# A change to a kernel

A Trainium2 kernel in Tile for eight cores. Each change is traced through the code before it is run; then its result is given, and at the end why.

## The inputs

From the reference program:

~~~python
kernel_name = 'mk_pixart_resid_d2_seqx_r8_27b010'
~~~

The reference program's inputs, by name, type and shape, before any split over the cores:

~~~text
x: bfloat16 [16, 128, 128]
ctx_1024: bfloat16 [16, 128, 128]
condB_tau: bfloat16 [16]
fside_BxS2_0: bfloat16 [16, 128]
L0_xcond_Wq: bfloat16 [128, 128]
L0_xcond_bq: bfloat16 [128]
L0_xcond_Wk: bfloat16 [128, 128]
L0_xcond_bk: bfloat16 [128]
L0_xcond_Wv: bfloat16 [128, 128]
L0_xcond_bv: bfloat16 [128]
L0_xcond_Wo: bfloat16 [128, 128]
L0_xcond_bo: bfloat16 [128]
L0_ffn_Wg: bfloat16 [128, 8]
L0_ffn_W1: bfloat16 [8, 128, 512]
L0_ffn_b1: bfloat16 [8, 512]
L0_ffn_W2: bfloat16 [8, 512, 128]
L0_ffn_b2: bfloat16 [8, 128]
L1_xcond_Wq: bfloat16 [128, 128]
L1_xcond_bq: bfloat16 [128]
L1_xcond_Wk: bfloat16 [128, 128]
L1_xcond_bk: bfloat16 [128]
L1_xcond_Wv: bfloat16 [128, 128]
L1_xcond_bv: bfloat16 [128]
L1_xcond_Wo: bfloat16 [128, 128]
L1_xcond_bo: bfloat16 [128]
L1_ffn_Wg: bfloat16 [128, 8]
L1_ffn_bg: bfloat16 [8]
L1_ffn_W1: bfloat16 [8, 128, 512]
L1_ffn_b1: bfloat16 [8, 512]
L1_ffn_W2: bfloat16 [8, 512, 128]
L1_ffn_b2: bfloat16 [8, 128]
~~~

## The kernel

This version passes the check below.

~~~python
import numpy as np
import ml_dtypes
import concourse.bass as bass
import concourse.tile as tile
from concourse import mybir
from concourse.replica_groups import get_cc_xor_peer_info
BF = mybir.dt.bfloat16
F32 = mybir.dt.float32
I32 = mybir.dt.int32
ACT = mybir.ActivationFunctionType
ALU = mybir.AluOpType
AX = mybir.AxisListType
B8 = ("core_a", "core_b", "hbm")
E = 8
POOL_RS = ("m10", "m11")
SQ8 = 1.0 / float(np.sqrt(8.0))
def input_shard_spec():
    return {
        "x": (B8, None, None),
        "ctx_1024": (B8, None, None),
        "condB_tau": (B8,),
        "fside_BxS2_0": (B8, None),
    }
class Bank:
    def __init__(self, kind, shape, dt, name):
        self.kind, self.shape, self.dt, self.name = kind, shape, dt, name
        self.left, self.slot, self.end, self._t = 0, None, 0.0, None
    def __getitem__(self, i):
        return self._t[i]
class Op:
    def __init__(self, eng, dur, fn, deps, banks, bonus):
        self.eng, self.dur, self.fn, self.deps, self.banks, self.bonus = eng, dur, fn, deps, banks, bonus
        self.users, self.level, self.start, self.end, self.alts, self.rows = [], 0.0, None, None, [], 128
class Order:
    OUT = {"pe": 190.0, "act": 150.0, "dve": 140.0, "pool": 160.0, "dma": 0.0}
    SAME = {"pe": 0.0, "act": 130.0, "dve": 120.0, "pool": 60.0}
    def __init__(self, kinds, name="b"):
        self.name = name
        self.ops, self.last, self.readers, self.kinds = [], {}, {}, kinds
        self.n, self.given = 0, set()
        self.bonus = None
    def bank(self, kind, shape, dt=F32):
        self.n += 1
        return Bank(kind, shape, dt, f"{self.name}{kind}{self.n}")
    def ready(self, key, t):
        o = Op("dma", 0.0, None, [], [], 0.0)
        o.start = o.end = t
        self.last.setdefault(key, []).append(o)
    def op(self, eng, dur, fn, r=(), w=(), banks=(), alts=()):
        deps = []
        for k in list(r) + list(w):
            deps += self.last.get(k, [])
        for k in w:
            deps += self.readers.get(k, [])
        o = Op(eng, dur, fn, list(dict.fromkeys(deps)), list(banks), self.bonus)
        o.alts = list(alts)
        for d in o.deps:
            d.users.append(o)
        for k in r:
            assert k in self.last or k in self.given, k
            self.readers.setdefault(k, []).append(o)
        for k in w:
            self.last.setdefault(k, []).append(o)
            self.readers[k] = []
        for b in banks:
            b.left += 1
        self.ops.append(o)
        return o
    def order(self):
        seen, stack = set(), [(o, False) for o in self.ops]
        while stack:
            o, back = stack.pop()
            if back:
                o.lead = o.bonus if o.bonus is not None else max([u.lead for u in o.users], default=0.0)
                o.level = o.dur + max([u.level + (self.SAME[o.eng] if u.eng == o.eng else self.OUT[o.eng]) for u in o.users], default=0.0)
            elif id(o) not in seen:
                seen.add(id(o))
                stack.append((o, True))
                stack += [(u, False) for u in o.users if id(u) not in seen]
        for o in self.ops:
            o.level += o.lead
        free = {"pe": 0.0, "act": 1500.0, "dve": 800.0, "pool": 5500.0}
        slots = {k: [0.0] * n for k, n in self.kinds.items()}
        todo, done, rows = list(self.ops), [], 128
        while todo:
            cand = []
            for o in todo:
                if any(d.end is None for d in o.deps):
                    continue
                bank_t = 0.0
                for k in slots:
                    need = sum(b.slot is None and b.kind == k for b in o.banks)
                    if need:
                        bank_t = max(bank_t, (sorted(s for s in slots[k] if s is not None) + [1e18] * need)[need - 1])
                if bank_t >= 1e18:
                    continue
                pickd = None
                for eng, dur, fn in [(o.eng, o.dur, o.fn)] + o.alts:
                    t = max(free[eng], bank_t)
                    if eng == "pe" and o.rows != rows:
                        dur += 109.0
                    if eng == "pe" and t < 5000.0:
                        dur *= 1.7
                    for d in o.deps:
                        t = max(t, d.end + (self.SAME[eng] if d.eng == eng else self.OUT[d.eng]))
                    if pickd is None or t + dur < pickd[0] + pickd[2]:
                        pickd = (t, eng, dur, fn)
                cand.append((pickd, o))
            assert cand, "no instruction can be ordered"
            first = min(cand, key=lambda c: c[0][0])
            near = [c for c in cand if c[0][1] == first[0][1] and c[0][0] <= first[0][0] + 20.0]
            (t, eng, dur, fn), o = max(near, key=lambda c: c[1].level)
            for b in o.banks:
                if b.slot is None:
                    b.slot = min((s, i) for i, s in enumerate(slots[b.kind]) if s is not None)[1]
                    slots[b.kind][b.slot] = None
            rows = o.rows if eng == "pe" else rows
            o.eng, o.dur, o.fn, o.start, o.end = eng, dur, fn, t, t + dur
            free[eng] = o.end
            for b in o.banks:
                b.left -= 1
                b.end = max(b.end, o.end + self.OUT[eng])
                if b.left == 0:
                    slots[b.kind][b.slot] = b.end
            todo.remove(o)
            done.append(o)
        return done
    def as_recorded(self):
        free = {k: list(range(n)) for k, n in self.kinds.items()}
        for o in self.ops:
            for b in o.banks:
                if b.slot is None:
                    b.slot = free[b.kind].pop(0)
                b.left -= 1
                if b.left == 0:
                    free[b.kind].append(b.slot)
        return self.ops
    def keep_busy(self, done, fn, start, share):
        res, end = [], start
        for o in done:
            if o.eng == "pe":
                stop = end + (o.start - 40.0 - end) * share
                while True:
                    dur = 107.0 if end < 5000.0 else 56.0
                    if end + dur > stop:
                        break
                    f = Op("pe", dur, fn, [], [], 0.0)
                    f.start, f.end = end, end + dur
                    res.append(f)
                    end += dur
                end = max(end, o.end)
            res.append(o)
        return res
def mmc(n):
    return max(25.0, 0.495 * n + 2.5)
def dps(n, ptr=0):
    return (62 + n) * 1.04 + 60 * ptr
def dsb(n, ptr=0):
    return (66 + n) * 1.04 + 60 * ptr
def aps(n, ptr=0):
    return (61 + n) * 0.833 + 93 * ptr
def asb(n, ptr=0):
    return (112 + n) * 0.833 + 93 * ptr
def kernel(tc, ins, outs):
    nc = tc.nc
    out = outs[0]
    pe, dve, act, pool, sp = nc.tensor, nc.vector, nc.scalar, nc.gpsimd, nc.sync
    tab = np.zeros((128, 132), np.float32)
    tab[:, 0:128] = np.eye(128)
    for p in range(128):
        tab[p, 128 + (p % 32) // 8] = 1.0
    tab_d = nc.inline_tensor(tab.astype(ml_dtypes.bfloat16), name="tab")
    KINDS = {"h": 4, "m": 3}
    BASE = {"h": 0, "m": 4, "fill": 7}
    S = Order(KINDS)
    with (
        tc.sbuf_pool(name="w", bufs=1) as wp,
        tc.psum_pool(name="ps", bufs=1) as ps,
        tc.tile_pool(name="dr", bufs=1, space=bass.MemoryType.DRAM) as dp,
        nc.allow_non_contiguous_dma(reason="small bias and per-key tables"),
    ):
        cnt = [0]
        kept, replay, scratch, mark = {}, {}, [], [False]
        def T(shape, dt=BF):
            key = (tuple(shape), dt)
            if key in replay and replay[key]:
                return replay[key].pop(0)
            cnt[0] += 1
            t = wp.tile(shape, dt, name=f"t{cnt[0]}")
            kept.setdefault(key, []).append(t)
            if mark[0]:
                scratch.append(t)
            return t
        hw_t, sw_t, q_t, hw_done = [190.0], [1500.0], [0.0], []
        def load(eng, key, out_, in_, nbytes):
            eng.dma_start(out=out_, in_=in_)
            x = max(7.0, nbytes / 340.0)
            if eng is pool:
                issue = sw_t[0]
                sw_t[0] += 520.0
            else:
                issue = hw_t[0]
                if len(hw_done) >= 8:
                    issue = max(issue, hw_done[-8])
                hw_t[0] = issue + 364.0
            st = max(issue + 1000.0, q_t[0])
            q_t[0] = st + x
            if eng is not pool:
                hw_done.append(st + x + 900.0)
            S.ready(key, st + x + 900.0)
        zero = T([128, 128])
        dve.memset(zero[:], 0.0)
        act.preload_act_table_set("natural_log_exp_and_others")
        KB = 1024
        x0, ctx, tabt = T([128, 2, 128]), T([128, 2, 128]), T([128, 132])
        ident = tabt[:, 0:128]
        WN = ("k", "q", "v", "o")
        wraw = [T([128, 4, 128]) for l in range(2)]
        tau, dlt, rows, dltb = T([128, 2]), T([128, 2]), T([128, 6, 128]), T([128, 2, 128])
        dve.memset(rows[:], 0.0)
        w1, wb, w2, wgr, wgb, b2 = {}, {}, {}, {}, {}, {}
        for l in range(2):
            w1[l], wb[l], w2[l] = T([128, E, 512]), T([128, E, 512]), T([128, E, 4, 128])
            wgr[l], wgb[l], b2[l] = T([128, E]), T([128, E]), T([128, 128])
            dve.memset(wgb[l][96:128], 0.0)
            dve.memset(wgr[l][96:128], 0.0)
            dve.memset(b2[l][:], 0.0)
        load(sp, "x0", x0[:], ins["x"].rearrange("b s d -> s b d"), 64 * KB)
        load(act, "ctx", ctx[:], ins["ctx_1024"].rearrange("b s d -> s b d"), 64 * KB)
        load(sp, "tab", tabt[:], tab_d[:], 33 * KB)
        load(act, "wr0k", wraw[0][:, 0, :], ins["L0_xcond_Wk"][:], 32 * KB)
        load(sp, "tau", tau[:], ins["condB_tau"][:].unsqueeze(0).to_broadcast([128, 2]), 4 * KB)
        load(act, "wr0q", wraw[0][:, 1, :], ins["L0_xcond_Wq"][:], 32 * KB)
        load(sp, "wr0v", wraw[0][:, 2, :], ins["L0_xcond_Wv"][:], 32 * KB)
        load(sp, "dlt", dlt[:], ins["fside_BxS2_0"].rearrange("b s -> s b"), 30 * KB)
        for i, n in enumerate(("bq", "bv", "bo")):
            load(pool, f"{n}0", rows[0:1, i, :], ins[f"L0_xcond_{n}"][:].unsqueeze(0), 256)
        load(sp, "wr0o", wraw[0][:, 3, :], ins["L0_xcond_Wo"][:], 32 * KB)
        for l in range(2):
            load(sp, f"b1{l}", w1[l][127:128], ins[f"L{l}_ffn_b1"][:].unsqueeze(0), 8 * KB)
            load(sp, f"wgr{l}", wgr[l][0:127, :], ins[f"L{l}_ffn_Wg"][0:127, :], 2 * KB)
            load(sp, f"wgb{l}", wgb[l][0:127, :], ins[f"L{l}_ffn_Wg"][127:128, :].to_broadcast([127, E]), 2 * KB)
            if l == 1:
                load(sp, "wgr1", wgr[1][127:128, :], ins["L1_ffn_bg"][:].unsqueeze(0), 16)
            if l == 1:
                load(sp, "dltb", dltb[:], ins["fside_BxS2_0"].rearrange("b s -> (b s)").unsqueeze(0).to_broadcast([128, 256]).rearrange("p (b s) -> p b s", b=2), 64 * KB)
            load(pool if l == 0 else sp, f"b2{l}", b2[l][0:E], ins[f"L{l}_ffn_b2"][:], 2 * KB)
            for h in range(2):
                es = slice(4 * h, 4 * h + 4)
                load(sp, f"w1{l}{h}", w1[l][0:127, es, :], ins[f"L{l}_ffn_W1"][es, 0:127].rearrange("e d f -> d e f"), 508 * KB)
                load(sp, f"wb{l}{h}", wb[l][0:127, es, :], ins[f"L{l}_ffn_W1"][es, 127:128, :].rearrange("e d f -> d e f").to_broadcast([127, 4, 512]), 508 * KB)
                load(sp, f"w2{l}{h}", w2[l][:, es], ins[f"L{l}_ffn_W2"][es].rearrange("e (p c) d -> p e c d", c=4), 512 * KB)
            if l == 0:
                for i, n in enumerate(WN):
                    load(sp, f"wr1{n}", wraw[1][:, i, :], ins[f"L1_xcond_W{n}"][:], 32 * KB)
                for i, n in enumerate(("bq", "bv", "bo")):
                    load(sp, f"{n}1", rows[0:1, 3 + i, :], ins[f"L1_xcond_{n}"][:].unsqueeze(0), 256)
        ones = T([128, 128])
        epst = T([128, 1], F32)
        dve.memset(ones[:], 0.0)
        dve.memset(ones[0:1], 1.0)
        dve.memset(epst[:], 1e-5)
        half = T([128, 1], F32)
        dve.memset(half[:], -0.5)
        xnm, gbs = {}, {}
        for l in range(2):
            for t in range(2):
                xnm[l, t] = T([128, 128])
                dve.memset(xnm[l, t][:, 127:128], 1.0)
                gbs[l, t] = T([128, 128])
                pool.memset(gbs[l, t][:, E:128], 0.0)
        dltb_s, exact_bufs = None, None
        def evac(dst, src, n, half, **k):
            S.op("dve", dps(n // 2 if half else n), lambda: dve.tensor_copy(dst, src()), alts=[("act", aps(n), lambda: act.copy(dst, src()))], **k)
        exps = []
        def layernorm(tag, xk, xt, xn, w):
            st, mv, lv, rs, xnT = T([128, 6], F32), T([128, 2], F32), T([128, 1], F32), T([128, 1], F32), T([128, 128])
            S.op("dve", 202, lambda: dve.bn_stats(st[:], xt), r=xk, w=[tag + "st"])
            S.op("dve", 75, lambda: dve.bn_aggr(mv[:], st[:]), r=[tag + "st"], w=[tag + "mv"])
            if tag in POOL_RS:
                S.op("dve", 70, lambda: dve.tensor_scalar(lv[:], mv[:, 1:2], 1e-5, None, ALU.add), r=[tag + "mv"], w=[tag + "lv"])
                S.op("pool", 505, lambda: pool.tensor_tensor(rs[:], lv[:], half[:], ALU.pow), r=[tag + "lv"], w=[tag + "rs"])
            else:
                exps.append(S.op("act", 188, lambda: act.activation(lv[:], mv[:, 1:2], ACT.Ln, bias=epst[:]), r=[tag + "mv"], w=[tag + "lv"]))
                exps.append(S.op("act", 94, lambda: act.activation(rs[:], lv[:], ACT.Exp, scale=-0.5), r=[tag + "lv"], w=[tag + "rs"]))
            S.op("dve", 256, lambda: dve.tensor_scalar(xn[:, 0:w], xt[:, 0:w], mv[:, 0:1], rs[:], ALU.subtract, ALU.mult), r=xk + [tag + "rs"], w=[tag + "xn"])
            p = S.bank("m", [128, 128], BF)
            S.op("pe", mmc(128), lambda: pe.transpose(p[:], xn[:], ident), r=[tag + "xn", "tab"], w=[tag + "p"], banks=[p])
            evac(xnT[:], lambda: p[:], 128, 1, r=[tag + "p"], w=[tag + "xnT"], banks=[p])
            return tag + "xnT", xnT
        tau_s, mtau, ed = T([128, 2], F32), T([128, 2, 4], F32), T([128, 2], F32)
        S.op("dve", 70, lambda: dve.tensor_scalar(tau_s[:], tau[:], SQ8, None, ALU.mult), r=["tau"], w=["tau_s"])
        for b in range(2):
            S.op("dve", 131, lambda b=b: dve.tensor_scalar(mtau[:, b, :], tabt[:, 128:132], tau_s[:, b : b + 1], None, ALU.mult), r=["tau_s", "tab"], w=[f"mtau{b}"])
        exps.append(S.op("act", 95, lambda: act.activation(ed[:], dlt[:], ACT.Exp, scale=SQ8), r=["dlt"], w=["ed"]))
        NOK = 66
        off, okt, edlim = T([128, NOK], F32), T([128, NOK]), T([128, 2], F32)
        S.op("pool", 177, lambda: pool.tensor_scalar(edlim[:], ed[:], 1e-13, 1e13, ALU.max, ALU.min), r=["ed"], w=["edlim"])
        S.op("pool", 146, lambda: pool.tensor_tensor(off[:, 64:66], edlim[:], ed[:], ALU.subtract), r=["edlim", "ed"], w=["off"])
        ctxT = T([128, 256])
        p_ctx = S.bank("m", [128, 256], BF)
        for b in range(2):
            S.op("pe", mmc(128), lambda b=b: pe.transpose(p_ctx[:, 128 * b : 128 * b + 128], ctx[:, b, :], ident), r=["ctx", "tab"], w=["ctxp"], banks=[p_ctx])
        evac(ctxT[:], lambda: p_ctx[:], 256, 1, r=["ctxp"], w=["ctxT"], banks=[p_ctx])
        wT = [T([128, 4, 128]) for l in range(2)]
        kz = T([128, 2, 2, 4, 128])
        vA = T([128, 2, 2, 16, 9])
        for l in range(2):
            S.op("dve", 100, lambda l=l: dve.tensor_copy(vA[:, l, :, :, 8], ed[:].unsqueeze(2).to_broadcast([128, 2, 16])), r=["ed"], w=[f"va{l}o"])
        def attn_weights(l):
            S.bonus = None
            for i, n in enumerate(WN):
                p = S.bank("m", [128, 128], BF)
                S.op("pe", mmc(128), lambda p=p, i=i: pe.transpose(p[:], wraw[l][:, i, :], ident), r=[f"wr{l}{n}", "tab"], w=[f"wtp{l}{n}"], banks=[p])
                evac(wT[l][:, i, :], lambda p=p: p[:], 128, 1, r=[f"wtp{l}{n}"], w=[f"wt{l}{n}"], banks=[p])
        def keys_values(l, exact=False):
            for b in range(2):
                p = S.bank("m", [128, 128])
                if not exact:
                    S.op("pe", mmc(128), lambda p=p, b=b: pe.matmul(p[:], wT[l][:, 0, :], ctxT[:, 128 * b : 128 * b + 128], start=True, stop=True), r=[f"wt{l}k", "ctxT"], w=[f"kp{l}{b}"], banks=[p])
                    def by_act(p=p, b=b):
                        for j in range(4):
                            act.activation(kz[:, l, b, j, :], p[:], ACT.Copy, scale=mtau[:, b, j : j + 1])
                    S.op("dve", 602, lambda p=p, b=b: dve.tensor_tensor(kz[:, l, b], p[:].unsqueeze(1).to_broadcast([128, 4, 128]), mtau[:, b, :].unsqueeze(2).to_broadcast([128, 4, 128]), ALU.mult), r=[f"kp{l}{b}", f"mtau{b}"], w=[f"kz{l}{b}"], banks=[p], alts=[("act", 4 * aps(128, 1), by_act)])
                pv = S.bank("m", [128, 128])
                def vmm(pv=pv, b=b):
                    pe.matmul(pv[:], ones[:], rows[:, 3 * l + 1, :], start=True, stop=False)
                    pe.matmul(pv[:], ctxT[:, 128 * b : 128 * b + 128], wT[l][:, 2, :], start=False, stop=True)
                S.op("pe", 2 * mmc(128), vmm, r=[f"wt{l}v", "ctxT", f"bv{l}"], w=[f"vp{l}{b}"], banks=[pv])
                if exact:
                    S.op("act", 251, lambda pv=pv, b=b: act.copy(vA[:, l, b, :, 0:8], pv[:].rearrange("k (h e) -> k h e", e=8)), r=[f"vp{l}{b}"], w=[f"va{l}{b}"], banks=[pv])
                    continue
                S.op("act", 251, lambda pv=pv, b=b: act.activation(vA[:, l, b, :, 0:8], pv[:].rearrange("k (h e) -> k h e", e=8), ACT.Copy, scale=ed[:, b : b + 1]), r=[f"vp{l}{b}", "ed"], w=[f"va{l}{b}"], banks=[pv])
        LEAD = 1500.0
        def attention(l, b, xk, xin, xout, xok, exact=False):
            tag, mark[0] = f"a{l}{b}", True
            S.bonus = LEAD * (1 - b)
            xn = T([128, 128])
            nk, xnT = layernorm(tag, xk, xin, xn, 128)
            q = S.bank("m", [128, 128])
            S.op("pe", mmc(128), lambda: pe.matmul(q[:], rows[:, 3 * l, :], ones[:], start=True, stop=False), r=[f"bq{l}"], w=[tag + "q0"], banks=[q])
            S.op("pe", mmc(128), lambda: pe.matmul(q[:], wT[l][:, 1, :], xnT[:], start=False, stop=True), r=[f"wt{l}q", nk, tag + "q0"], w=[tag + "q"], banks=[q])
            qT, pT = T([128, 128]), T([128, 4, 4, 128])
            evac(qT[:], lambda: q[:], 128, 0, r=[tag + "q"], w=[tag + "qT"], banks=[q])
            scs = [S.bank("h", [128, 4, 128]) for g in range(4)]
            o = S.bank("m", [128, 16, 9])
            def score(gs):
                for j in range(4):
                    for g in gs:
                        r = slice(32 * g, 32 * g + 32)
                        kk = kz[r, l, b, j, :]
                        pe.matmul(scs[g][:, j, :], qT[r, :] if exact else kk, kk if exact else qT[r, :], start=True, stop=True, skip_group_check=True)
            for gs in ((0, 1), (2, 3)):
                S.op("pe", 8 * 58, lambda gs=gs: score(gs), r=[tag + "qT", f"kz{l}{b}"], w=[f"{tag}s{g}" for g in gs], banks=[scs[g] for g in gs]).rows = 32
            for g in range(4):
                if exact:
                    raw, cen, mx, ex = exact_bufs[g % 2]
                    S.op("dve", 600, lambda g=g, raw=raw: dve.tensor_tensor(raw[:], scs[g][:], dltb_s[:, b : b + 1, :].to_broadcast([128, 4, 128]), ALU.add), r=[f"{tag}s{g}", "dltb_s"], w=[f"{tag}raw{g}"], banks=[scs[g]])
                    S.op("dve", 600, lambda raw=raw, mx=mx: dve.reduce_max(mx[:], raw[:], axis=AX.X), r=[f"{tag}raw{g}"], w=[f"{tag}mx{g}"])
                    S.op("dve", 600, lambda raw=raw, cen=cen, mx=mx: dve.tensor_tensor(cen[:], raw[:], mx[:].unsqueeze(2).to_broadcast([128, 4, 128]), ALU.subtract), r=[f"{tag}raw{g}", f"{tag}mx{g}"], w=[f"{tag}cen{g}"])
                    exps.append(S.op("act", 478, lambda cen=cen, ex=ex: act.activation(ex[:], cen[:], ACT.Exp), r=[f"{tag}cen{g}"], w=[f"{tag}ex{g}"]))
                    tp = S.bank("m", [128, 4, 128], BF)
                    def flip(tp=tp, ex=ex):
                        for j in range(4):
                            pe.transpose(tp[:, j, :], ex[:, j, :], ident)
                    S.op("pe", 4 * 66, flip, r=[f"{tag}ex{g}"], w=[f"{tag}tp{g}"], banks=[tp])
                    S.op("act", 478, lambda g=g, tp=tp: act.copy(pT[:, g], tp[:]), r=[f"{tag}tp{g}"], w=[f"{tag}p{g}"], banks=[tp])
                else:
                    exps.append(S.op("act", 478, lambda g=g: act.activation(pT[:, g], scs[g][:], ACT.Exp), r=[f"{tag}s{g}"], w=[f"{tag}p{g}"], banks=[scs[g]]))
            for g in range(4):
                def pv(g=g):
                    for j in range(4):
                        h = 4 * g + j
                        pe.matmul(o[:, h, :], pT[:, g, j, :], vA[:, l, b, h, :], start=True, stop=True, skip_group_check=True)
                S.op("pe", 4 * 35, pv, r=[f"{tag}p{g}", f"va{l}{b}", f"va{l}o"], w=[tag + "o"], banks=[o])
            rd, ao, aoT = T([128, 16, 1], F32), T([128, 16, 8]), T([128, 128])
            S.op("dve", 165, lambda: dve.reciprocal(rd[:], o[:, :, 8:9]), r=[tag + "o"], w=[tag + "rd"], banks=[o])
            if not exact:
                lim, at = T([128, 16], F32), 16 * (2 * l + b)
                S.op("pool", 212, lambda: pool.tensor_scalar(lim[:], rd[:, :, 0], 1e-30, 1e15, ALU.max, ALU.min), r=[tag + "rd"], w=[tag + "lim"])
                S.op("pool", 176, lambda: pool.tensor_tensor(off[:, at : at + 16], lim[:], rd[:, :, 0], ALU.subtract), r=[tag + "lim", tag + "rd"], w=["off"])
            S.op("dve", 202, lambda: dve.tensor_tensor(ao[:], o[:, :, 0:8], rd[:].to_broadcast([128, 16, 8]), ALU.mult), r=[tag + "o", tag + "rd"], w=[tag + "ao"], banks=[o])
            p = S.bank("m", [128, 128], BF)
            S.op("pe", mmc(128), lambda: pe.transpose(p[:], ao[:].rearrange("q h e -> q (h e)"), ident), r=[tag + "ao"], w=[tag + "aop"], banks=[p])
            evac(aoT[:], lambda: p[:], 128, 1, r=[tag + "aop"], w=[tag + "aoT"], banks=[p])
            r = S.bank("m", [128, 128])
            S.op("pe", mmc(128), lambda: pe.matmul(r[:], ones[:], rows[:, 3 * l + 2, :], start=True, stop=False), r=[f"bo{l}", tag + "ao"], w=[tag + "r0"], banks=[r])
            S.op("pe", mmc(128), lambda: pe.matmul(r[:], aoT[:], wT[l][:, 3, :], start=False, stop=True), r=[tag + "aoT", f"wt{l}o", tag + "r0"], w=[tag + "r"], banks=[r])
            S.op("dve", 202, lambda: dve.tensor_tensor(xout, r[:], xin, ALU.add), r=[tag + "r"] + xk, w=[xok], banks=[r])
            mark[0] = False
        wg = {}
        def expert_weights(l):
            S.bonus = None
            for e in range(E):
                def sub(eng, e=e):
                    eng.tensor_tensor(w1[l][0:127, e], w1[l][0:127, e], wb[l][0:127, e], ALU.subtract)
                S.op("pool", 1105, lambda f=sub: f(pool), r=[f"w1{l}{e // 4}", f"wb{l}{e // 4}"], w=[f"we{l}{e}"], alts=[("dve", dsb(256), lambda f=sub: f(dve))] if l == 0 else [])
            wgf = T([128, E], F32)
            wg[l] = T([128, 2, E])
            S.op("pool", 155, lambda: pool.tensor_tensor(wgf[:], wgr[l][:], wgb[l][:], ALU.subtract), r=[f"wgr{l}", f"wgb{l}"], w=[f"wgf{l}"])
            S.op("pool", 130, lambda: pool.tensor_copy(wg[l][:, 0, :], wgf[:]), r=[f"wgf{l}"], w=[f"wgh{l}"])
            S.op("pool", 155, lambda: pool.tensor_tensor(wg[l][:, 1, :], wgf[:], wg[l][:, 0, :], ALU.subtract), r=[f"wgf{l}", f"wgh{l}"], w=[f"wg{l}"])
        def moe(l, t, xk, xin, xout, xok):
            tag, mark[0] = f"m{l}{t}", True
            S.bonus = LEAD * (1 - t)
            nk, xnT = layernorm(tag, xk, xin, xnm[l, t], 127)
            lg = S.bank("m", [128, E])
            def router():
                pe.matmul(lg[:], xnT[:], wg[l][:, 0, :], start=True, stop=False)
                pe.matmul(lg[:], xnT[:], wg[l][:, 1, :], start=False, stop=True)
            S.op("pe", 50, router, r=[nk, f"wg{l}"], w=[tag + "lg"], banks=[lg])
            top, sm, z, u, g0, gat = T([128, 8], F32), T([128, 1], F32), T([128, E], F32), T([128, E], F32), T([128, E], F32), T([128, E], F32)
            gb, gT = gbs[l, t], T([128, 128])
            S.op("dve", 73, lambda: dve.max(top[:], lg[:]), r=[tag + "lg"], w=[tag + "top"], banks=[lg])
            S.op("dve", 69, lambda: dve.tensor_tensor(sm[:], top[:, 0:1], top[:, 1:2], ALU.add), r=[tag + "top"], w=[tag + "sm"])
            S.op("dve", 133, lambda: dve.tensor_scalar(z[:], lg[:], top[:, 1:2], None, ALU.max), r=[tag + "top", tag + "lg"], w=[tag + "z"], banks=[lg])
            if l == 0:
                exps.append(S.op("act", 193, lambda: act.activation(u[:], z[:], ACT.Exp, scale=-2.0, bias=sm[:]), r=[tag + "z", tag + "sm"], w=[tag + "u"]))
                u1 = T([128, E], F32)
                S.op("dve", 73, lambda: dve.tensor_scalar(u1[:], u[:], 1.0, 1e30, ALU.add, ALU.min), r=[tag + "u"], w=[tag + "u1"])
                S.op("dve", 119, lambda: dve.reciprocal(g0[:], u1[:]), r=[tag + "u1"], w=[tag + "g0"])
            else:
                sm2 = T([128, 1], F32)
                S.op("dve", 69, lambda: dve.tensor_scalar(sm2[:], sm[:], -0.5, None, ALU.mult), r=[tag + "sm"], w=[tag + "sm2"])
                S.op("act", 193, lambda: act.activation(u[:], z[:], ACT.Tanh, bias=sm2[:]), r=[tag + "z", tag + "sm2", "gelu"], w=[tag + "u"])
                S.op("dve", 73, lambda: dve.tensor_scalar(g0[:], u[:], 0.5, 0.5, ALU.mult, ALU.add), r=[tag + "u"], w=[tag + "g0"])
            S.op("dve", 138, lambda: dve.scalar_tensor_tensor(gat[:], lg[:], top[:, 1:2], g0[:], ALU.is_ge, ALU.mult), r=[tag + "lg", tag + "top", tag + "g0"], w=[tag + "gat"], banks=[lg])
            w1v = w1[l][:].rearrange("d e (p c) -> d e c p", c=4)
            prev = [xk, xin]
            for e in range(E):
                h = S.bank("h", [128, 4, 128])
                hT = T([128, 4, 128])
                he, ye = f"{tag}h{e}", f"{tag}y{e}"
                def up(h=h, e=e):
                    for c in range(4):
                        pe.matmul(h[:, c, :], w1v[:, e, c, :], xnT[:], start=True, stop=True, skip_group_check=True)
                S.op("pe", 4 * mmc(128), up, r=[nk, f"we{l}{e}", f"b1{l}"], w=[he], banks=[h])
                if l == 1:
                    S.op("act", 478, lambda h=h, hT=hT: act.activation(hT[:], h[:], ACT.Gelu), r=[he, "gelu"], w=[he + "T"], banks=[h])
                else:
                    S.op("act", 478, lambda h=h, hT=hT: act.activation(hT[:], h[:], ACT.Relu), r=[he], w=[he + "T"], banks=[h], alts=[("dve", 598, lambda h=h, hT=hT: dve.tensor_scalar(hT[:], h[:], 0.0, None, ALU.max))])
                y = S.bank("m", [128, 128])
                def down(y=y, hT=hT, e=e):
                    for c in range(4):
                        pe.matmul(y[:], hT[:, c, :], w2[l][:, e, c, :], start=(c == 0), stop=(c == 3), skip_group_check=True)
                S.op("pe", 4 * mmc(128), down, r=[he + "T", f"w2{l}{e // 4}"], w=[ye], banks=[y])
                last = e == E - 1
                acc = None if last else T([128, 128], F32)
                dst = xout if last else acc[:]
                S.op("dve", 263, lambda dst=dst, y=y, e=e, pv=prev[1]: dve.scalar_tensor_tensor(dst, y[:], gat[:, e : e + 1], pv, ALU.mult, ALU.add), r=prev[0] + [ye, tag + "gat"], w=[xok if last else ye + "a"], banks=[y])
                prev = [[ye + "a"], dst]
                if e == 3:
                    S.op("dve", 73, lambda: dve.tensor_copy(gb[:, 0:E], gat[:]), r=[tag + "gat"], w=[tag + "gb"])
                    gp = S.bank("m", [128, 128], BF)
                    S.op("pe", mmc(128), lambda: pe.transpose(gp[:], gb[:], ident), r=[tag + "gb"], w=[tag + "gp"], banks=[gp])
                    evac(gT[:], lambda: gp[:], 128, 1, r=[tag + "gp"], w=[tag + "gT"], banks=[gp])
                    bp = S.bank("m", [128, 128])
                    S.op("pe", mmc(128), lambda: pe.matmul(bp[:], gT[:], b2[l][:], start=True, stop=True), r=[tag + "gT", f"b2{l}"], w=[tag + "bp"], banks=[bp])
                    nx = T([128, 128], F32)
                    S.op("dve", 202, lambda nx=nx, pv=prev[1]: dve.tensor_tensor(nx[:], bp[:], pv, ALU.add), r=prev[0] + [tag + "bp"], w=[tag + "nx"], banks=[bp])
                    prev = [[tag + "nx"], nx[:]]
            mark[0] = False
        x1, x2, x3 = [[T([128, 128], F32) for t in range(2)] for i in (1, 2, 3)]
        x4 = [T([128, 128]) for t in range(2)]
        onesc, cnts, bad = T([128, 128]), T([128, 1], F32), T([128, 1], I32)
        bads, worst = T([128, 8, 1], I32), T([128, 1], I32)
        again = T([128, 8, 128])
        dve.memset(onesc[:], 1.0)
        flag = []
        def network(exact):
            del exps[:]
            if not exact:
                attn_weights(0)
            keys_values(0, exact)
            for t in range(2):
                attention(0, t, ["x0"], x0[:, t, :], x1[t][:], f"x1{t}", exact)
            if not exact:
                expert_weights(0)
            for t in range(2):
                moe(0, t, [f"x1{t}"], x1[t][:], x2[t][:], f"x2{t}")
            if not exact:
                attn_weights(1)
            keys_values(1, exact)
            if not exact:
                expert_weights(1)
            for t in range(2):
                attention(1, t, [f"x2{t}"], x2[t][:], x3[t][:], f"x3{t}", exact)
            S.ready("gelu", 0.0)
            S.bonus = None
            pre = S.op("act", 1283, lambda: act.preload_act_table_set("gelu_and_others"), w=["gelu"])
            if not exact:
                S.bonus = 1e5
                p = S.bank("m", [128, NOK])
                S.op("dve", 130, lambda: dve.tensor_scalar(okt[:], off[:], 0.0, None, ALU.is_equal), r=["off"], w=["okt"])
                S.op("pe", 50, lambda: pe.matmul(p[:], onesc[:], okt[:], start=True, stop=True), r=["okt"], w=["okp"], banks=[p])
                S.op("dve", 130, lambda: dve.reduce_sum(cnts[:], p[:], axis=AX.X), r=["okp"], w=["cnts"], banks=[p])
                S.op("dve", 70, lambda: dve.tensor_scalar(bad[:], cnts[:], -1.0, float(128 * NOK), ALU.mult, ALU.add), r=["cnts"], w=["bad"])
                S.op("pool", 1000, lambda: cc.remote_dma_broadcast_einops(bads[:], bad[:], remote_sem=cc.sems[2], repeat="R p f -> S p R f"), r=["bad"], w=["sent"])
                S.bonus = None
            for t in range(2):
                moe(1, t, [f"x3{t}"], x3[t][:], x4[t][:], f"x4{t}")
            if not exact:
                S.bonus = 1e6
                S.op("pool", 2500, lambda: cc.wait_inc(cc.sems[2], 16, acquire=[bads[:]]), r=["sent", "m11rs"], w=["bads"])
                S.op("dve", 100, lambda: dve.reduce_max(worst[:], bads[:, :, 0], axis=AX.X), r=["bads"], w=["worst"])
                S.op("pe", 1400, lambda: flag.append(nc.values_load(worst[0:1], min_val=0, max_val=128 * NOK)), r=["worst"], w=["flag"])
                S.bonus = None
            for o_ in exps:
                pre.deps.append(o_)
                o_.users.append(pre)
        def emit(order):
            for o_ in order:
                for b in o_.banks:
                    if b._t is None:
                        b._t = ps.tile(b.shape, b.dt, name=b.name, offset=2048 * (BASE[b.kind] + b.slot))
                o_.fn()
        network(False)
        every = [dp.tile([8, 128, 128], BF, name=f"every{t}", addr_space="Local") for t in range(2)]
        for t in range(2):
            sp.dma_start(out=every[t][:].rearrange("b s d -> (b s d)").rearrange("(p c) -> p c", p=128), in_=w2[1][:, 0:2].rearrange("p e c d -> p (e c d)"))
        fill_t = ps.tile([128, 512], F32, name="fill", offset=2048 * BASE["fill"])
        def fill():
            pe.matmul(fill_t[:, 0:128], zero[:], zero[:], start=True, stop=True)
        def fallback():
            nonlocal S, dltb_s, exact_bufs
            with tc.If(flag[0] > 0):
                S = Order(KINDS, "f")
                S.given = {"x0", "tab", "ctxT", "dltb", *(f"{k}{l}" for l in range(2) for k in ("bq", "bv", "bo", "wg", "b1", "b2")), *(f"wt{l}{n}" for l in range(2) for n in WN), *(f"we{l}{e}" for l in range(2) for e in range(E)), *(f"w2{l}{h}" for l in range(2) for h in range(2)), *(f"kz{l}{b}" for l in range(2) for b in range(2))}
                for key, ts in kept.items():
                    replay[key] = [t_ for t_ in ts if t_ in scratch]
                dltb_s = T([128, 2, 128], F32)
                exact_bufs = [(T([128, 4, 128], F32), T([128, 4, 128], F32), T([128, 4], F32), T([128, 4, 128])) for i in range(2)]
                S.op("dve", 300, lambda: dve.tensor_scalar(dltb_s[:], dltb[:], SQ8, None, ALU.mult), r=["dltb"], w=["dltb_s"])
                for l in range(2):
                    S.op("dve", 100, lambda l=l: dve.memset(vA[:, l, :, :, 8], 1.0), w=[f"va{l}o"])
                act.preload_act_table_set("natural_log_exp_and_others")
                network(True)
                emit(S.as_recorded())
                cc.remote_dma_broadcast_einops(again[:], x4[0][:], remote_sem=cc.sems[3], repeat="R p f -> S p R f")
                cc.wait_inc(cc.sems[3], 16, acquire=[again[:]])
                sp.dma_start(out=out.rearrange("(r t) s d -> t s r d", t=2)[0], in_=again[:])
        def exchange(cc, t, sem, first):
            for arm in tc.SwitchCoreId([mybir.EngineType.Pool]):
                rank = arm.logical % 8
                route = [get_cc_xor_peer_info(arm.logical - rank + r, r, node_id_4=arm.node_id_4) for r in range(8)]
                if rank:
                    to = route[rank]
                    cc.remote_dma(every[t][rank], x4[t][:], remote_sem=sem, pid=to.peer_pid, routing_id=to.peer_routing_id, dma_engine_mask=to.peer_dma_mask)
                else:
                    if first:
                        cc.wait_entry_barrier(synchronizes=[every[0][:], every[1][:]])
                    cc.wait_inc(sem, sum(bin(route[r].peer_dma_mask).count("1") for r in range(1, 8)), acquire=[every[t][:]])
            rows_of = out.rearrange("(r t) s d -> t r s d", t=2)[t]
            act.dma_start(out=rows_of[0], in_=x4[t][:])
            sp.dma_start(out=rows_of[1:8], in_=every[t][1:8])
        order = S.keep_busy(S.order(), fill, 500.0, 1.0)
        first_send = next(i for i, o_ in enumerate(order) if o_ in S.last["sent"])
        with tc.manual_schedule():
            emit(order[:first_send])
        with tc.collective(replica_groups=[list(range(8))], shared_outs=[every[0][:], every[1][:], bads[:], again[:]], sems=4) as cc:
            with tc.manual_schedule():
                emit(order[first_send:])
            exchange(cc, 0, cc.sems[0], True)
            fallback()
            exchange(cc, 1, cc.sems[1], False)
~~~

## The check

Each version is built for the chip and then run in the instruction-level simulator with its race detector on. The run must end, and the outputs must be finite and agree with the reference within bounds. A version can fail by a data race, a semaphore race, a deadlock, NaN or inf, wrong values, a read of memory that it has not written, or a refusal by the build. The simulator fills memory that was never written with NaN and refuses most reads of bytes that still belong to an earlier tile. Tile gives a tile its slot at its first write; tiles of one tag take their slots in the order in which the code first writes them, while other ready work may be reordered; a deadlock over slots is found when the kernel is built. The race detector takes semaphore waits and drains, with what follows from them, as order. Queue order serves between TensorE's matmuls and transposes, except in the row-tile case below; on another engine it does not order a compute instruction's write after an earlier compute instruction's read, whatever the distance. It also counts as data races, when nothing orders them, two engines on one PSUM bank and 32-partition quadrant, reads included; two matmuls from different row tiles of one tiling mode into one bank and quadrant; and two Pool instructions in which different Q7 cores both read or both write the same 16 partitions, the cores being counted from each operand's start partition. A wait on an engine's compute instruction covers its earlier compute instructions. Most reads of SBUF or PSUM bytes last written under another tensor's name are refused, padding included.

## Change 1, to the kernel above

~~~diff
--- before.py
+++ after.py
@@ -170,7 +170,7 @@
     for p in range(128):
         tab[p, 128 + (p % 32) // 8] = 1.0
     tab_d = nc.inline_tensor(tab.astype(ml_dtypes.bfloat16), name="tab")
-    KINDS = {"h": 4, "m": 3}
+    KINDS = {"h": 4, "m": 4}
     BASE = {"h": 0, "m": 4, "fill": 7}
     S = Order(KINDS)
     with (
@@ -331,7 +331,7 @@
                     S.op("act", 251, lambda pv=pv, b=b: act.copy(vA[:, l, b, :, 0:8], pv[:].rearrange("k (h e) -> k h e", e=8)), r=[f"vp{l}{b}"], w=[f"va{l}{b}"], banks=[pv])
                     continue
                 S.op("act", 251, lambda pv=pv, b=b: act.activation(vA[:, l, b, :, 0:8], pv[:].rearrange("k (h e) -> k h e", e=8), ACT.Copy, scale=ed[:, b : b + 1]), r=[f"vp{l}{b}", "ed"], w=[f"va{l}{b}"], banks=[pv])
-        LEAD = 1500.0
+        LEAD = 2500.0
         def attention(l, b, xk, xin, xout, xok, exact=False):
             tag, mark[0] = f"a{l}{b}", True
             S.bonus = LEAD * (1 - b)
~~~

### Trace

1. The hunks.
   - Hunk 1: `KINDS = {"h": 4, "m": 3}` becomes `{"h": 4, "m": 4}`. This touches the slot lists in `Order.order` and `as_recorded`, and the offsets of the PSUM tiles of kind "m". `BASE = {"h": 0, "m": 4, "fill": 7}` is unchanged.
   - Hunk 2: `LEAD` goes from 1500.0 to 2500.0. It feeds `S.bonus` in `attention` and `moe`, so it affects only the order in which ready operations are picked.

2. Hunk 1, bank arithmetic. The emitter writes `b._t = ps.tile(b.shape, b.dt, name=b.name, offset=2048 * (BASE[b.kind] + b.slot))`. Before, m slots 0 to 2 gave banks 4, 5 and 6. Now slots 0 to 3 give banks 4 to 7, and slot 3 sits at offset 2048 * 7 = 14336. The end is 16384 bytes, exactly the 16 KiB of a PSUM partition, so nothing runs out of bounds. The "h" banks stay 0 to 3.

3. Question: does anything else own bank 7? `fill_t = ps.tile([128, 512], F32, name="fill", offset=2048 * BASE["fill"])` has offset 14336 and 512 * 4 = 2048 bytes, which is the whole of bank 7. The two ranges coincide.

4. Question: does the planner ever hand out slot 3? In `order`, `slots["m"]` starts as `[0.0, 0.0, 0.0, 0.0]`, and the choice is `min((s, i) ...)`.
   - First trip: the first m bank takes (0.0, 0), slot 0, and on release the slot gets `b.end`, a time above 2900.
   - Second and third trips: (0.0, 1) and (0.0, 2) are smaller than any released time.
   - Fourth trip: (0.0, 3) is smaller than any released time, so slot 3 is taken by the fourth m bank, whatever operation that is. The choice does not depend on `LEAD`.
   - Later trips take the earliest-freed slot, so slot 3 comes round among dozens of m banks (eight `y` banks in each `moe` call alone).

5. Question: do fills stand before and after that fourth bank? `keep_busy(S.order(), fill, 500.0, 1.0)` puts fill matmuls into every PE gap that is long enough for one.
   - First trips: `ctx` is issued at 554, starts at 1554, takes 193 and is ready at 2647. `tab` is issued at 918 and is ready at about 2917. The first real transpose therefore starts near 2917, and (2917 - 40 - 500) / 107 gives about 22 fills ahead of it. `fill_t` is first written there and holds bank 7 before any m bank exists.
   - Middle: PE waits for layernorm, exp and softmax chains, each several hundred ns long, so 56 ns fills follow throughout both layers.
   - Last: gaps in the final `moe` still receive fills, emitted by `emit(order[first_send:])`. `fill_t` is one tile object for all of them, so its last access lies near the end of the PE stream.

6. Follow the ownership. An m tile in slot 3 makes its first write by a PE transpose or matmul while `fill_t` owns the same bytes. For a normal m reuse, the bank's `left` count reaches 0 before the slot is given again, so the older tile's last access precedes the new first write. For `fill_t` no such accounting exists: it is not a `Bank`, and `Order` does not know of it. A tile is released after all of its accessors. The accessors of `fill_t` include fills emitted after the m tile's first write, and `with tc.manual_schedule():` keeps the emitted order. So the first write waits for the release, the release waits for later fills, and the fills stand behind that write on the same PE queue. That is a cycle over a slot, which the build finds.

7. Were the overlap admitted instead, what would follow? `pe.matmul(fill_t[:, 0:128], zero[:], zero[:], start=True, stop=True)` would write bank 7 while DVE or ACT reads an m tile there. The Trainium skill's PSUM page says a TensorE write against a VectorE or ScalarE access of the same bank and quadrant is a collision, and `start=True` clears the bank's written bits and overwrites data. That would be a race or zeros. It ranks behind the cycle, because the build comes first.

8. Fallback path: `as_recorded` pops slots 0 to 3 in turn, so bank 7 is used there too, but after all fills. It adds nothing earlier.

9. Hunk 2. `o.lead` only adds to `o.level`, used in `max(near, ...)`. Dependencies and slots are still checked through `o.deps` and `bank_t`, so any resulting order respects them. This closes harmlessly.

10. Weighing: the overlap of m slot 3 with `fill_t` is certain on every plan. It is met first as a wait for a slot that a later instruction on the same queue must free. A bank race between fills and readers is the next possibility, if explicit offsets were not held as slots; the printed lines do not show the allocator itself. The forecast is a deadlock found at the build.

Verdict before the run: it deadlocks (chance of passing: 3 in 100).

### Result

The version deadlocked.

~~~text
concourse.bass_interp.DeadlockException: Deadlock detected!
Tile bm3_444 (needed by I-445, InstMatmult from kernel.py::314) is waiting for a slot of tag 'offset=14336 bytes=2048 bufs=1 align_bytes=32' of pool 'ps' (bufs=1); all of that tag's slots are held by fill_395.
If the tiles on a line above must be live at the same time, raise bufs= for their tag or give some of them another tag.
If tiles on the same bytes must be live at the same time, give one of them other bytes, for example with offset= or a larger ring window.
Core 0, ins I-448, InstMatmult from kernel.py::288 deadlocked waiting for instruction I-445, InstMatmult from kernel.py::314 to start in instruction I-448
Core 0, ins I-450, InstMatmult from kernel.py::320 deadlocked waiting for instruction I-448, InstMatmult from kernel.py::288 to start in instruction I-450
Core 0, ins I-452, InstTensorCopy from kernel.py::274 deadlocked waiting for instruction I-445, InstMatmult from kernel.py::314 to complete in instruction I-452
Core 0, ins I-454, InstTensorCopy from kernel.py::274 deadlocked waiting for instruction I-448, InstMatmult from kernel.py::288 to complete in instruction I-454
Core 0, ins I-454, InstTensorCopy from kernel.py::274 deadlocked waiting for instruction I-452, InstTensorCopy from kernel.py::274 to start in instruction I-454
Core 0, ins I-455, InstMatmult from kernel.py::523 deadlocked waiting for instruction I-450, InstMatmult from kernel.py::320 to start in instruction I-455
Core 0, ins I-456, InstMatmult from kernel.py::523 deadlocked waiting for instruction I-455, InstMatmult from kernel.py::523 to start in instruction I-456
Core 0, ins I-458, InstMatmult from kernel.py::314 deadlocked waiting for instruction I-456, InstMatmult from kernel.py::523 to start in instruction I-458
Core 0, ins I-458, InstMatmult from kernel.py::314 deadlocked waiting for instruction I-445, InstMatmult from kernel.py::314 to start in instruction I-458
[cut]
~~~

## Trying a fix

Steps 3 and 6 found it: `bm3_444` (I-445) waits at offset 14336, held by `fill_395`; 4 + 4 + 1 makes nine banks. Keeping four m banks takes one from h, at BASE 3. `as_recorded` pops four h slots before any release, so the fallback needs its old layout.

~~~diff
--- before.py
+++ after.py
@@ -171,6 +171,6 @@
         tab[p, 128 + (p % 32) // 8] = 1.0
     tab_d = nc.inline_tensor(tab.astype(ml_dtypes.bfloat16), name="tab")
-    KINDS = {"h": 4, "m": 4}
-    BASE = {"h": 0, "m": 4, "fill": 7}
+    KINDS = {"h": 3, "m": 4}
+    BASE = {"h": 0, "m": 3, "fill": 7}
     S = Order(KINDS)
     with (
@@ -525,5 +525,6 @@
             nonlocal S, dltb_s, exact_bufs
             with tc.If(flag[0] > 0):
-                S = Order(KINDS, "f")
+                S = Order({"h": 4, "m": 3}, "f")
+                BASE["m"] = 4
                 S.given = {"x0", "tab", "ctxT", "dltb", *(f"{k}{l}" for l in range(2) for k in ("bq", "bv", "bo", "wg", "b1", "b2")), *(f"wt{l}{n}" for l in range(2) for n in WN), *(f"we{l}{e}" for l in range(2) for e in range(E)), *(f"w2{l}{h}" for l in range(2) for h in range(2)), *(f"kz{l}{b}" for l in range(2) for b in range(2))}
                 for key, ts in kept.items():
~~~

The main plan now uses h banks 0 to 2, m banks 3 to 6 and fill bank 7, eight in all. Each score operation takes two h banks, and each is freed by its own exp, so three suffice in `order`. The fallback has no fills and returns to banks 0 to 6. The risk is the new planned order, from three h banks and the larger `LEAD`, which may expose another wait or race; dependencies still bind it, so a pass is likely. Chance of passing: 86 in 100.

The patched version passed the check.

The pass confirms that four m banks, three h banks and the fills fit once each has its own bytes, with `LEAD` at 2500.0 in the same run; the patched version was not run on a chip. The patch cures the fault. It gives up the fourth h bank in the main plan, so the second score pair waits for an exp of the first, and the fallback keeps three m banks. Whether the fallback's branch was taken is not shown.

## Why change 1 failed

The rule comes from Tile and is borne out by the message: a slot stays held until the last accessor of its tile, and a first write on the same bytes waits for that. Under `manual_schedule()` the later fills cannot move ahead of that write. In the passing kernel the same fills and `BASE` were safe because three m slots ended at bank 6.

On a chip. The build stops while the instructions are being ordered, so no program exists and nothing reaches a chip.

The trace in hindsight. The forecast was right, and by the real cause; steps 3, 4 and 6 decided it, and they hold. By the bank counter, the fourth slot went to the third bank recorded, that of the transpose of Wq: the planned order differs from the recorded one. Step 5's account of gaps up to the final `moe` is an estimate, and the cycle needs only the fills queued behind the waiting write. The result settles step 10's doubt whether explicit offsets are held as slots. Step 7's collision was not run; the patched version lacks it, since m stays off bank 7. Step 9's view of `LEAD` fits the patched version, which keeps 2500.0 and passes, though no run tested that hunk alone.

To carry over. When a slot count rises in a planner that turns slots into fixed PSUM offsets, add base and highest slot and compare with the ranges of the planner's other kinds and with every tile placed outside the planner, here `fill_t`, whose accessors run on both sides of the new tile's first write.
